# A change to a kernel

A Trainium2 kernel in raw Bass. Each change is traced through the code before it is run; then its result is given, and at the end why.

## The inputs

From the reference program:

~~~python
kernel_name = 'mk_adj_preln_d2_adj_r2_81eb5b'
_drawn_inputs = setup_inputs
def setup_inputs(seed: int=0):
    np.random.seed(seed)
    _w = jnp.asarray
    def _rec_inputs():
        import jax
        import jax.numpy as jnp
        _gk = jax.random.key(seed)
        x = -0.0005207 + 1.001 * jax.random.normal(jax.random.fold_in(_gk, 1), (8192, 128), jnp.float32)
        _w = (1.0 + jnp.arange(8192, dtype=jnp.float32)) ** (-0.5)
        _w = _w / _w.mean()
        _pij = jnp.clip(0.000488281 * _w[:, None] * _w[None, :], 0.0, 1.0)
        _a = jax.random.uniform(jax.random.fold_in(_gk, 2), (8192, 8192)) < _pij
        adj = _a.astype(jnp.int32)
        return (x, adj)
    x, adj = _rec_inputs()
    def _L0_gnn_setup():
        import jax, jax.numpy as jnp
        import numpy as np
        N = 4096
        D_IN = 128
        D_OUT = 128
        NEG_INF = -9000000000000000.0
        key = jax.random.key(seed)
        k1, k2, k3, k4 = jax.random.split(key, 4)
        node_features = jax.random.normal(k1, (N, D_IN), dtype=jnp.float32)
        adjacency_matrix = jax.random.randint(k2, (N, N), 0, 2, dtype=jnp.int32)
        W = jax.random.normal(k3, (D_OUT, D_IN), dtype=jnp.float32) / np.sqrt(D_IN)
        b_W = jnp.zeros((D_OUT,), dtype=jnp.float32)
        a_vec = jax.random.normal(k4, (2 * D_OUT,), dtype=jnp.float32) / np.sqrt(2 * D_OUT)
        b_a = jnp.zeros((1,), dtype=jnp.float32)
        return {'node_features': node_features, 'adjacency_matrix': adjacency_matrix, 'W': W, 'b_W': b_W, 'a_vec': a_vec, 'b_a': b_a}
    _L0_gnn_all = _L0_gnn_setup()
    _L0_gnn_in = {k: v for k, v in _L0_gnn_all.items() if k in ('W', 'b_W', 'a_vec', 'b_a')}
    del _L0_gnn_all
    def _L1_gnn_setup():
        import jax, jax.numpy as jnp
        import numpy as np
        N, F_IN, F_OUT = (4096, 128, 128)
        ALPHA = 0.2
        NEG = -9000000000000000.0
        key = jax.random.key(seed)
        k1, k2, k3, k4, k5 = jax.random.split(key, 5)
        h = jax.random.normal(k1, (N, F_IN), dtype=jnp.float32)
        adj = jax.random.randint(k2, (N, N), 0, 2, dtype=jnp.int32)
        W_w = jax.random.normal(k3, (F_IN, F_OUT), dtype=jnp.float32) / np.sqrt(F_IN)
        W_b = jax.random.normal(k4, (F_OUT,), dtype=jnp.float32) * 0.01
        a = jax.random.normal(k5, (2 * F_OUT, 1), dtype=jnp.float32) / np.sqrt(2 * F_OUT)
        return {'h': h, 'adj': adj, 'W_w': W_w, 'W_b': W_b, 'a': a}
    _L1_gnn_all = _L1_gnn_setup()
    _L1_gnn_in = {k: v for k, v in _L1_gnn_all.items() if k in ('W_w', 'W_b', 'a')}
    del _L1_gnn_all
    return {'x': x, 'adj': adj, 'L0_gnn_W': _L0_gnn_in['W'], 'L0_gnn_b_W': _L0_gnn_in['b_W'], 'L0_gnn_a_vec': _L0_gnn_in['a_vec'], 'L0_gnn_b_a': _L0_gnn_in['b_a'], 'L1_gnn_W_w': _L1_gnn_in['W_w'], 'L1_gnn_W_b': _L1_gnn_in['W_b'], 'L1_gnn_a': _L1_gnn_in['a']}
def setup_inputs(seed=0):
    import zlib
    import numpy as np
    out = dict(_drawn_inputs(seed))
    spreads = {'L0_gnn_b_W': (0.0, 0.1)}
    factors = {'L1_gnn_W_b': 6.954}
    for name, (base, spread) in spreads.items():
        noise = np.random.default_rng([zlib.crc32(name.encode()), seed]).standard_normal(out[name].shape)
        drawn = base * np.exp(spread * noise) if base else spread * noise
        out[name] = jnp.asarray(drawn.astype(out[name].dtype))
    for name, factor in factors.items():
        out[name] = (out[name] * factor).astype(out[name].dtype)
    return out
~~~

## The kernel

This version passes the check below. Parts that the changes do not touch are left out, as marked.

~~~python
import concourse.bass as bass
from concourse import mybir
from contextlib import ExitStack
import math
NODES = 8192
DIM = 128
LAYERS = 2
EPS = 1e-5
TILE = 128
TILES = NODES // TILE
ONE, POS_T, NEG_S = DIM, DIM + 1, DIM + 2
EXT = DIM + 3
# ... lines 13 to 18 left out
WORDS = NODES // PLANES
BANK = 512
QUARTERS = 4
QCOLS = NODES // QUARTERS
# ... lines 23 to 33 left out
X_GROUPS = TILES // X_GROUP
NODE_ROUNDS = 7
class EdgeList:
    def __init__(self, ident, tile, part, parts, cap, groups, chunks, base):
# ... lines 38 to 43 stand in the diff
        parts = 8 if t == 0 else 2 if t < 4 else 1
        cap = 48 if t == 0 else 32 if t < 8 else 24 if t < 20 else 16
        groups = 0 if t == 0 else 16 if t < 8 else 8
        mean = EDGES_PER_ROW * NODES * (math.sqrt(t + 1) - math.sqrt(t)) / math.sqrt(TILES) / parts
        chunks = math.ceil((mean + MARGIN * math.sqrt(mean)) / TILE)
        for part in range(parts):
            lists.append(EdgeList(len(lists), t, part, parts, cap, groups, chunks, base))
# ... lines 51 to 56 stand in the diff
MAX_PICKS = max(e.cap * e.chunks for e in LISTS)
class Unit:
    def __init__(self, tile, lists, first, last):
        self.tile, self.lists, self.first, self.last = tile, lists, first, last
def plan_rounds():
    heavy, light = list(range(12)), list(range(12, TILES))
    order = light[-10:]
    rest = light[:-10]
    for i in range(12):
        order += [heavy[i]] + rest[3 * i:3 * i + 3]
    order += rest[36:]
    extract = {}
    for k, t in enumerate(order):
        if t:
            extract.setdefault(k + 1, []).extend(OF_TILE[t])
        else:
            for v, e in enumerate(OF_TILE[0]):
                extract.setdefault(k + 3 + 4 * v, []).append(e)
    n = 0
    for k in sorted(extract):
        extract[k].sort(key=lambda e: e.tile == 0)
        for e in extract[k]:
            e.order, e.round = n, k
            n += 1
    units = []
    for t in range(TILES):
        if t == 0:
            units += [Unit(0, [e], i == 0, i == len(OF_TILE[0]) - 1) for i, e in enumerate(OF_TILE[0])]
        else:
            units.append(Unit(t, OF_TILE[t], True, True))
    waiting = sorted(units, key=lambda u: u.lists[-1].order)
    sums, k, budget = {}, NODE_ROUNDS + 1, 0
# ... lines 89 to 95 stand in the diff
                break
            if k < TILES and budget < min(size, 14):
                break
            budget -= size
            lists += len(u.lists)
            sums.setdefault(k, []).append(waiting.pop(0))
        k += 1
    return order, extract, units, sums, k
ORDER, EXTRACT, UNITS, SUMS, ROUNDS = plan_rounds()
TURN_0 = ORDER.index(0)
SUM_ORDER = [[u for k in range(ROUNDS) for u in SUMS.get(k, [])], UNITS]
FIRST_UNIT = [0, len(UNITS)]
U_OF = [{id(u): n for n, u in enumerate(us)} for us in SUM_ORDER]
FINISHED = [[u.tile for u in us if u.last] for us in SUM_ORDER]
F_OF = [{t: n for n, t in enumerate(ts)} for ts in FINISHED]
G_OF = []
for _us in SUM_ORDER:
    _n = len(G_OF) * len(LISTS)
    G_OF.append({e.id: _n + i for i, e in enumerate(e for u in _us for e in u.lists)})
GATHERED, SUMMED, _done, _slots = [{}, {}], [{}, {}], 0, [0] * LIST_SLOTS
for _l, _us in enumerate(SUM_ORDER):
    for _u in _us:
        for _e in _u.lists:
            _done += _e.chunks
            _slots[G_OF[_l][_e.id] % LIST_SLOTS] += _e.chunks
            SUMMED[_l][_e.id] = _done
            GATHERED[_l][_e.id] = _slots[G_OF[_l][_e.id] % LIST_SLOTS]
IN_ORDER = [[e for u in us for e in u.lists] for us in SUM_ORDER]
BY_G = IN_ORDER[0] + IN_ORDER[1]
KEPT = [sum(not e.groups and e.order <= n for e in LISTS) for n in range(len(LISTS))]
PARTIAL_OF = [{id(u): sum(not (v.first and v.last) for v in SUM_ORDER[l][:n]) + l * len(OF_TILE[0])
# ... lines 127 to 133 stand in the diff
    st_dram = [nc.dram_tensor(f"t_and_neg_s_{l}", (2, NODES), F32, kind="Internal").ap() for l in range(LAYERS)]
    x1_dram = nc.dram_tensor("x_after_layer_0", (NODES, DIM), F32, kind="Internal").ap()
    with ExitStack() as ctx:
        def sb(name, shape, dt):
            return ctx.enter_context(nc.sbuf_tensor(name, shape, dt))
# ... lines 139 to 142 left out
        adj_sb = sb("adj_sb", [128, ADJ_SLOTS, HCOLS], I32)
        sign_bytes, gathered_bytes = 2 * NODES, LIST_SLOTS * MAX_CHUNKS * TABLE * 4
        work = sb("work", [128, sign_bytes + gathered_bytes], FP8)
        sign = work[:, 0:sign_bytes].rearrange("p (s c) -> p s c", s=2)
        gathered = work[:, sign_bytes:sign_bytes + gathered_bytes].bitcast(F32).rearrange("p (s c d) -> p s c d", s=LIST_SLOTS, d=TABLE)
        member = sb("member", [128, CHUNKS * TILE], FP8)
# ... lines 149 to 152 left out
        found = sb("found", [128, 2, MAX_CAP], F32)
        found_i = sb("found_i", [128, 2, MAX_CAP], I32)
        word_i = sb("word_i", [128, 2, MAX_CAP], I32)
        bits = sb("bits", [128, 2, MAX_CAP * PLANES], I32)
        column = sb("column", [128, 2, MAX_CAP * PLANES], F32)
# ... lines 158 to 164 stand in the diff
        rank = sb("rank", [128, 2, MAX_CHUNKS], F32)
        at_rank = sb("at_rank", [128, 2, MAX_PICKS], F32)
        chosen_sum = sb("chosen_sum", [128, 2, MAX_CHUNKS], F32)
        source = sb("source", [128, CHUNKS], I32)
        row_of = sb("row_of", [128, CHUNKS], F32)
        degree = sb("degree", [128, len(LISTS)], F32)
        tile_degree = sb("tile_degree", [128, 2, 1], F32)
        true_degree = sb("true_degree", [128, QUARTERS * TILES], F32)
        overfull = sb("overfull", [128, len(LISTS)], F32)
# ... lines 174 to 196 left out
        ident_h = sb("ident_h", [128, PLANES, 128], F16)
        averager = sb("averager", [128, 128], F32)
        minus_half = sb("minus_half", [128, 1], F32)
        before = sb("before", [128, 2, 128], F32)
        count_h = sb("count_h", [128, MAX_CHUNKS * TILE], F16)
        word_part = sb("word_part", [128, WORDS], F16)
        bit_word = sb("bit_word", [128, PLANES], I32)
        plane_col = sb("plane_col", [128, PLANES], F32)
        count_s = sb("count_s", [128, MAX_CAP], F32)
# ... lines 206 to 220 left out
        degrees = sb("degrees", [128, 2], F32)
# ... lines 222 to 224 left out
        use_general = sb("use_general", [128, 1], I32)
# ... lines 226 to 234 left out
        cast_done, pack_done, words_kept = sem("cast_done"), sem("pack_done"), sem("words_kept")
        tops_done, degree_known, offset_ready, split_ready, member_ready, list_turned, list_ready = \
            sem("tops_done"), sem("degree_known"), sem("offset_ready"), sem("split_ready"), sem("member_ready"), \
            sem("list_turned"), sem("list_ready")
# ... lines 239 to 245 left out
        s_spread, z_done, leaky_done, prob_done, lone_done, weighted, chunk_summed = \
            sem("s_spread"), sem("z_done"), sem("leaky_done"), sem("prob_done"), sem("lone_done"), sem("weighted"), sem("chunk_summed")
# ... lines 248 to 255 left out
        units_in = [SUMS, {k: [u] for k, u in enumerate(UNITS)}]
        def tiles_of(units):
            return [u.tile for u in units if u.last]
        def lists_of(units):
            return [e for u in units for e in u.lists]
        def finish_index(l, t):
            return TILES * l + F_OF[l][t]
        def node_index(l, t):
            return t if l == 0 else TILES + F_OF[0][t]
# ... lines 265 to 274 left out
        def store_x_new(eng, l, t):
            n = finish_index(l, t)
            eng.wait_ge(x_done, n + 1)
            eng.dma_start(x_dst[l][t * TILE:(t + 1) * TILE, :], x_new[:, n % 4, :]).then_inc(x_stored[n % 4], 16)
        def store_table(eng, l, t):
            m = node_index(l, t)
# ... lines 281 to 288 left out
        def _(sp):
# ... lines 290 to 300 left out
            for k, t in enumerate(ORDER):
                for h in range(HALVES):
                    n = HALVES * k + h
                    if n >= ADJ_SLOTS:
                        sp.wait_ge(cast_done, QUARTERS // HALVES * (n - ADJ_SLOTS + 1))
# ... lines 306 to 316 left out
        def _(pool):
# ... lines 318 to 357 left out
            def node_sums(l, t):
# ... lines 359 to 365 left out
                else:
                    pool.wait_ge(summed_h, m)
                    pool.tensor_tensor(h_sum[:], h_sum[:], ext[:, m % EXT_SLOTS, 0:DIM], ALU.add).then_inc(summed_h, 1)
                pool.tensor_copy(nat_v[:, :, t:t + 1], ext[:, m % EXT_SLOTS, POS_T:NEG_S + 1].rearrange("p (c o) -> p c o", o=1)) \
                    .then_inc(st_kept, 1)
            def gather(l, e):
                g = G_OF[l][e.id]
                pool.wait_ge(list_ready, e.order + 1)
                if g >= LIST_SLOTS:
                    pool.wait_ge(chunk_summed, SUMMED[(g - LIST_SLOTS) // len(LISTS)][BY_G[g - LIST_SLOTS].id])
# ... lines 376 to 379 left out
            for k in range(ROUNDS + 1):
# ... lines 381 to 390 left out
                for t in tiles_of(SUMS.get(k - 1, [])):
                    power(node_index(1, t))
                for e in lists_of(SUMS.get(k + 1, [])):
                    gather(0, e)
            for t in tiles_of(SUMS.get(ROUNDS - 1, [])):
# ... lines 396 to 400 left out
        def _(pe):
# ... lines 402 to 413 left out
            def pack(k, q):
                pe.wait_ge(cast_done, QUARTERS * k + q + 1)
                if q == 0:
                    if k:
                        before_it = ORDER[k - 1]
                        if before_it:
                            pe.wait_ge(tops_done, max(e.order for e in OF_TILE[before_it]) + 1 - KEPT[max(e.order for e in OF_TILE[before_it])])
# ... lines 421 to 425 left out
                for b in range(PLANES // QUARTERS * q, PLANES // QUARTERS * (q + 1)):
                    for h in range(2):
                        first = WORDS * b + BANK * h
                        mm = pe.matmul(packed[:, BANK * h:BANK * (h + 1)], ident_h[:, b, :], sign[:, k % 2, first:first + BANK],
                                       start=False, stop=(b == PLANES - 1), skip_group_check=True)
                mm.then_inc(pack_done, 1)
            def offsets(e):
                pe.wait_ge(degree_known, e.order + 1)
                if e.order:
                    pe.wait_ge(list_ready, e.order)
                pe.matmul(ps_list[:, 0:1], before[:, 0, :], degree[:, e.id:e.id + 1], start=True, stop=True)
                pe.matmul(ps_list[:, 1:2], before[:, 1, :], degree[:, e.id:e.id + 1], start=True, stop=True).then_inc(offset_ready, 1)
            def turn_list(e):
                pe.wait_ge(split_ready, e.order + 1)
                pe.wait_ge(member_ready, e.order + 1)
                width, p = SEL_C + e.cap, e.order % 2
# ... lines 442 to 447 left out
                mm.then_inc(list_turned, 1)
            def spread_s(l, units):
                lists = lists_of(units)
                if not lists:
                    return
                first = G_OF[l][lists[0].id]
                pe.wait_ge(s_ready, l + 1)
                if first:
                    pe.wait_ge(z_done, first)
                for e in lists:
                    g = G_OF[l][e.id]
                    for c in range(e.chunks):
                        col = MAX_CHUNKS * (g % LIST_SLOTS) + c
                        for part in range(3):
                            mm = pe.matmul(ps_s[:, col:col + 1], member[:, TILE * (e.base + c):TILE * (e.base + c + 1)],
                                           s_parts[:, e.tile, part:part + 1], start=(part == 0), stop=(part == 2), skip_group_check=True)
                    mm.then_inc(s_spread, 1)
            def wait_bank(n):
                l = n // len(UNITS)
                u = SUM_ORDER[l][n % len(UNITS)]
                if u.first and u.last:
                    pe.wait_ge(x_done, finish_index(l, u.tile) + 1)
                else:
                    pe.wait_ge(part_done, PARTIAL_OF[l][id(u)] + 1)
            def sum_unit(l, u):
                n = FIRST_UNIT[l] + U_OF[l][id(u)]
                if n >= 2:
                    wait_bank(n - 2)
                to = acc[n % 2][:, 0:DIM + 1]
                if u.last:
                    pe.wait_ge(lone_done, finish_index(l, u.tile) + 1)
                    pe.wait_ge(mean_kept, l + 1)
                    pe.matmul(to, lone[:, finish_index(l, u.tile) % 2, :], mean_row[:], start=True, stop=False, skip_group_check=True)
                for e in u.lists:
                    g = G_OF[l][e.id]
                    pe.wait_ge(rows_gathered[g % LIST_SLOTS], 16 * GATHERED[l][e.id])
                    for c in range(e.chunks):
                        w = SUMMED[l][e.id] - e.chunks + c
                        pe.wait_ge(weighted, w + 1)
                        pe.matmul(to, weights[:, w % WEIGHT_SLOTS, :], gathered[:, g % LIST_SLOTS, c, 0:DIM + 1],
                                  start=(not u.last and e is u.lists[0] and c == 0), stop=(e is u.lists[-1] and c == e.chunks - 1),
                                  skip_group_check=True).then_inc(chunk_summed, 1)
# ... lines 490 to 505 left out
            for k in range(ROUNDS + 1):
                units, fresh = SUMS.get(k, []), [node_index(1, t) for t in tiles_of(SUMS.get(k - 1, []))]
                lists = EXTRACT.get(k, [])
                if k < NODE_ROUNDS:
# ... lines 510 to 512 left out
                    for q in range(QUARTERS):
                        for m in ms[len(ms) * q // QUARTERS:len(ms) * (q + 1) // QUARTERS]:
# ... lines 515 to 518 left out
                    for e in lists:
                        offsets(e)
                        turn_list(e)
                    continue
                if k == NODE_ROUNDS:
# ... lines 524 to 541 stand in the diff
                        turn(m)
# ... lines 543 to 548 stand in the diff
            close_nodes(1)
            pe.wait_ge(broken_known, 1)
            pe.wait_ge(mean_kept, 2)
            pe.matmul(ps_t[:, 0:n_flags], averager[:], broken[:], start=True, stop=True).then_inc(broken_counted, 1)
            spread_s(1, UNITS[:1])
            for i, u in enumerate(UNITS):
                spread_s(1, UNITS[i + 1:i + 2])
                sum_unit(1, u)
        @block.scalar
        def _(act):
            def cast(k, q):
                n = HALVES * k + q // 2
                act.wait_ge(adj_loaded[n % ADJ_SLOTS], 16 * (n // ADJ_SLOTS + 1))
                if k >= 2:
                    act.wait_ge(pack_done, QUARTERS * (k - 2) + q + 1)
                t, part = ORDER[k], q % 2
                nc.scalar.activation(sign[:, k % 2, QCOLS * q:QCOLS * (q + 1)], adj_sb[:, n % ADJ_SLOTS, QCOLS * part:QCOLS * (part + 1)],
                                     ACT.Relu, saturate=False, accum_out=true_degree[:, QUARTERS * t + q:QUARTERS * t + q + 1]).then_inc(cast_done, 1)
            def keep_words():
                act.wait_ge(pack_done, QUARTERS * (TURN_0 + 1))
                nc.scalar.copy(words_0[:], packed[:]).then_inc(words_kept, 1)
            def copy_turned(m):
                act.wait_ge(turned, m + 1)
                if m >= 2:
                    act.wait_ge(projected, m - 1)
                nc.scalar.copy(centred_t[:, m % 2, :], ps_t[:, 0:DIM]).then_inc(copied, 1)
# ... lines 575 to 578 left out
            def exp(l, e):
                g = G_OF[l][e.id]
                act.wait_ge(leaky_done, g + 1)
                if g >= LIST_SLOTS:
                    act.wait_ge(weighted, SUMMED[(g - LIST_SLOTS) // len(LISTS)][BY_G[g - LIST_SLOTS].id])
                nc.scalar.activation(prob[:, g % LIST_SLOTS, 0:e.chunks], leaky[:, g % LIST_SLOTS, 0:e.chunks], ACT.Exp).then_inc(prob_done, 1)
            def node_0(m):
                if m == 0:
                    copy_turned(0)
                if m + 1 < TILES:
                    copy_turned(m + 1)
                    if (m + 1) % X_GROUP == X_GROUP - 1 and (m + 1) // X_GROUP + X_SLOTS < X_GROUPS:
# ... lines 591 to 596 stand in the diff
                    ms = NODES_OF_ROUND[k]
# ... lines 598 to 627 stand in the diff
                exp(1, e)
        @block.vector
        def _(dve):
            steps = [0]
            def step(ins):
                steps[0] += 1
                ins.then_inc(dve_steps, 1)
                return steps[0]
            def settle(n=None):
                dve.wait_ge(dve_steps, steps[0] if n is None else n)
# ... lines 638 to 651 left out
            def node_centre(m):
# ... lines 653 to 659 left out
                nc.vector.tensor_scalar(var_eps[:, m % 2, :], mean_var[:, m % 2, 1:2], EPS, None, ALU.add).then_inc(var_done, 1)
            def node_ext(m):
# ... lines 662 to 667 left out
                nc.vector.scalar_tensor_tensor(out=ext[:, m % EXT_SLOTS, :], in0=ps_h[:, 0:EXT], scalar=rstd[:, m % 2, 0:1],
                                               in1=bias[m // TILES][:], op0=ALU.mult, op1=ALU.add).then_inc(ext_done, 1)
# ... lines 670 to 677 left out
            for l in range(LAYERS):
# ... lines 679 to 683 left out
                step(nc.vector.tensor_scalar(b_wide[l][:], ident[:], 0.0, b_raw[l][:, 0:1], ALU.mult, ALU.add))
            settle()
# ... lines 686 to 695 left out
            settle()
            for l in range(LAYERS):
                step(nc.vector.tensor_scalar(bias[l][:, ONE:ONE + 1], bias[l][:, ONE:ONE + 1], 1.0, None, ALU.add))
            nc.vector.tensor_tensor(bias[0][:, NEG_S:NEG_S + 1], bias[0][:, NEG_S:NEG_S + 1], b_a_sb[:], ALU.subtract) \
                .then_inc(setup_dve, 1)
            settle()
            dve.wait_ge(setup_dve, LAYERS + 1)
            dve.wait_ge(constants, N_CONST)
            def group_tops(e):
# ... lines 705 to 712 stand in the diff
                    ins = nc.vector.max(out=slots[:, e.order % 2, 8 * i:8 * (i + 1)], in_=packed[:, first:WORDS:stride])
                    if i == e.groups - 1:
                        ins.then_inc(tops_done, 1)
                    else:
                        step(ins)
            def largest_of(out, start, other, rounds):
                at = start
                for r in range(rounds):
                    best = step(nc.vector.max(out=out[:, 8 * r:8 * (r + 1)], in_=at))
                    if r < rounds - 1:
# ... lines 723 to 725 left out
                        settle()
                        at = to
            def word_tops(e):
                p = e.order % 2
                if e.groups:
                    dve.wait_ge(tops_done, e.order + 1 - KEPT[e.order])
                    settle()
                    n = 8 * e.groups
# ... lines 734 to 741 stand in the diff
                p = e.order % 2
                settle()
                step(nc.vector.tensor_scalar(found_i[:, p, 0:e.cap], found[:, p, 0:e.cap], float(WORDS), None, ALU.mult))
            def read_word(e):
                p = e.order % 2
                settle()
                step(nc.vector.tensor_scalar(word_i[:, p, 0:e.cap], found_i[:, p, 0:e.cap], WORDS - 1, None, ALU.bitwise_and))
            def wide(tile, e):
                return tile[:, e.order % 2, 0:e.cap * PLANES].rearrange("p (s b) -> p s b", b=PLANES)
            def read_bits(e):
                p, shape = e.order % 2, [128, e.cap, PLANES]
                step(nc.vector.tensor_tensor(wide(bits, e), found_i[:, p, 0:e.cap].unsqueeze(2).to_broadcast(shape),
                                             bit_word[:].unsqueeze(1).to_broadcast(shape), ALU.bitwise_and))
            def read_columns(e):
                p, shape = e.order % 2, [128, e.cap, PLANES]
                settle(steps[0] - 1)
                step(nc.vector.tensor_tensor(wide(column, e), word_i[:, p, 0:e.cap].unsqueeze(2).to_broadcast(shape),
                                             plane_col[:].unsqueeze(1).to_broadcast(shape), ALU.add))
            def edge_keys(e):
                p, n = e.order % 2, e.cap * PLANES
                settle()
                step(nc.vector.scalar_tensor_tensor(out=keys[:, p, 0:n], in0=bits[:, p, 0:n], scalar=0.0, in1=column[:, p, 0:n],
                                                    op0=ALU.not_equal, op1=ALU.mult))
            def edge_tops(e):
# ... lines 766 to 783 stand in the diff
                begin = step(nc.vector.tensor_scalar(begun[:, p, 0:n], count_h[:, 0:n], row_list[:, p, 0:1], None, ALU.is_ge, saturate=False))
                dve.wait_ge(dve_steps, high)
                nc.vector.tensor_tensor(list_lo[:, p, OFF_C:OFF_C + width], row_list[:, p, 0:width], list_hi[:, p, OFF_C:OFF_C + width],
                                        ALU.subtract).then_inc(split_ready, 1)
                dve.wait_ge(dve_steps, begin)
                nc.vector.scalar_tensor_tensor(out=member[:, TILE * e.base:TILE * e.base + n], in0=count_h[:, 0:n],
                                               scalar=row_list[:, p, 1:2], in1=begun[:, p, 0:n], op0=ALU.is_lt, op1=ALU.mult, saturate=False) \
                    .then_inc(member_ready, 1)
                step(nc.vector.tensor_scalar(overfull[:, e.id:e.id + 1], row_list[:, p, 1:2], float(-n), None, ALU.add))
            def choose_sources(e):
                p, c, width = e.order % 2, e.chunks, SEL_C + e.cap
                lists = ps_list[:, 0:width * c].rearrange("p (c w) -> p c w", w=width)
                shape = [128, c, e.cap]
                flat = at_rank[:, p, 0:c * e.cap].rearrange("p (c s) -> p c s", s=e.cap)
                dve.wait_ge(list_turned, e.order + 1)
                step(nc.vector.tensor_tensor(rank[:, p, 0:c], place[:, 0:c], lists[:, :, OFF_C:OFF_C + 1].rearrange("p c o -> p (c o)"),
                                             ALU.subtract))
                step(nc.vector.tensor_copy(row_of[:, e.base:e.base + c], lists[:, :, ROW_C:ROW_C + 1].rearrange("p c o -> p (c o)")))
                settle(steps[0] - 1)
                step(nc.vector.tensor_tensor(flat, count_s[:, 0:e.cap].unsqueeze(1).to_broadcast(shape),
                                             rank[:, p, 0:c].unsqueeze(2).to_broadcast(shape), ALU.is_equal))
                settle()
                step(nc.vector.tensor_tensor(flat, flat, lists[:, :, SEL_C:width], ALU.mult))
                settle()
                step(nc.vector.tensor_reduce(chosen_sum[:, p, 0:c], flat, AX.X, ALU.add))
                settle()
                nc.vector.tensor_scalar(source[:, e.base:e.base + c], chosen_sum[:, p, 0:c], -1.0, 0.0, ALU.add, ALU.max) \
                    .then_inc(list_ready, 1)
            def add_s_and_t(l, e):
                g = G_OF[l][e.id]
                slot = g % LIST_SLOTS
                dve.wait_ge(rows_gathered[slot], 16 * GATHERED[l][e.id])
                if g >= LIST_SLOTS:
                    dve.wait_ge(leaky_done, g - LIST_SLOTS + 1)
                nc.vector.tensor_tensor(z[:, slot, 0:e.chunks], ps_s[:, MAX_CHUNKS * slot:MAX_CHUNKS * slot + e.chunks],
                                        gathered[:, slot, 0:e.chunks, POS_T:POS_T + 1].rearrange("p c o -> p (c o)"), ALU.add) \
                    .then_inc(z_done, 1)
            def leak(l, e):
                g = G_OF[l][e.id]
                slot = g % LIST_SLOTS
                dve.wait_ge(z_done, g + 1)
                if g >= LIST_SLOTS:
                    dve.wait_ge(prob_done, g - LIST_SLOTS + 1)
                nc.vector.scalar_tensor_tensor(out=leaky[:, slot, 0:e.chunks], in0=z[:, slot, 0:e.chunks], scalar=LEAK,
                                               in1=z[:, slot, 0:e.chunks], op0=ALU.mult, op1=ALU.max).then_inc(leaky_done, 1)
            def mark_lone(l, u):
# ... lines 830 to 832 left out
                ids = [e.id for e in OF_TILE[u.tile]]
                of_tile = degree[:, ids[0]:ids[0] + 1]
                dve.wait_ge(degree_known, max(e.order for e in OF_TILE[u.tile]) + 1)
                if len(ids) > 1:
                    step(nc.vector.tensor_reduce(tile_degree[:, n % 2, :], degree[:, ids[0]:ids[-1] + 1], AX.X, ALU.add))
                    settle()
# ... lines 839 to 841 left out
                nc.vector.tensor_scalar(lone[:, n % 2, :], ident[:], of_tile, None, ALU.is_gt).then_inc(lone_done, 1)
            def weigh(l, e):
                g = G_OF[l][e.id]
                slot = g % LIST_SLOTS
                dve.wait_ge(prob_done, g + 1)
                dve.wait_ge(list_ready, e.order + 1)
                for c in range(e.chunks):
                    w = SUMMED[l][e.id] - e.chunks + c
                    if w >= WEIGHT_SLOTS:
                        dve.wait_ge(chunk_summed, w - WEIGHT_SLOTS + 1)
                    nc.vector.tensor_scalar(weights[:, w % WEIGHT_SLOTS, :], row_name[:], row_of[:, e.base + c:e.base + c + 1],
                                            prob[:, slot, c:c + 1], ALU.is_equal, ALU.mult).then_inc(weighted, 1)
            def add_part(l, u):
                n = FIRST_UNIT[l] + U_OF[l][id(u)]
                of = u.lists[-1]
                dve.wait_ge(chunk_summed, SUMMED[l][of.id])
                if u.first and u.last:
                    return
                here = acc[n % 2][:, 0:DIM + 1]
                if u.first:
                    nc.vector.tensor_copy(part_sum[:, 0, :], here).then_inc(part_done, 1)
                else:
                    dve.wait_ge(part_done, PARTIAL_OF[l][id(u)])
                    i = OF_TILE[0].index(of)
                    nc.vector.tensor_tensor(part_sum[:, i % 2, :], part_sum[:, 1 - i % 2, :], here, ALU.add).then_inc(part_done, 1)
            def whole(l, u):
                if u.first:
                    n = FIRST_UNIT[l] + U_OF[l][id(u)]
                    return acc[n % 2]
                return part_sum[:, (len(OF_TILE[u.tile]) - 1) % 2, :]
            def invert(l, u):
# ... lines 873 to 876 left out
                if not u.first:
                    dve.wait_ge(part_done, PARTIAL_OF[l][id(u)] + 1)
                nc.vector.reciprocal(rden[:, n % 2, :], whole(l, u)[:, DIM:DIM + 1]).then_inc(rden_done, 1)
            def finish(l, u):
# ... lines 881 to 888 left out
                ins = nc.vector.scalar_tensor_tensor(out=x_new[:, n % 4, :], in0=whole(l, u)[:, 0:DIM], scalar=rden[:, n % 2, :],
                                                     in1=x_old[:, n % 4, :], op0=ALU.mult, op1=ALU.add)
                ins.then_inc(x_done, 1)
            def keep_largest(l, k, values):
                step(nc.vector.tensor_reduce(largest[:, n_limits * l + k:n_limits * l + k + 1], values, AX.X, ALU.max,
                                             apply_absolute_value=True))
            def open_layer(l):
                dve.wait_ge(st_kept, TILES * (l + 1))
                t_all, neg_s = nat[:, 0:TILES], nat[:, TILES:2 * TILES]
                if l:
                    dve.wait_ge(s_spread, len(LISTS))
# ... lines 900 to 911 left out
                settle()
                nc.vector.tensor_copy(s_parts[:, :, 2], s_left[:, 1, :]).then_inc(s_ready, 1)
                dve.wait_ge(mean_ready, l + 1)
                nc.vector.tensor_copy(mean_row[:, 0:DIM], ps_t[:, 0:DIM]).then_inc(mean_kept, 1)
            def mark_broken():
# ... lines 917 to 923 stand in the diff
                settle()
                step(nc.vector.tensor_tensor(broken[:, 0:LAYERS * n_limits], largest[:], limit_row[:], ALU.is_gt))
                step(nc.vector.tensor_tensor(broken[:, n_flags - 2:n_flags - 1], degrees[:, 0:1], degrees[:, 1:2], ALU.not_equal))
                step(nc.vector.tensor_scalar(broken[:, n_flags - 1:n_flags], fullest[:], 0.0, None, ALU.is_gt))
                settle()
                dve.engine_nop().then_inc(broken_known, 1)
            def choose_path():
                dve.wait_ge(broken_counted, 1)
# ... lines 932 to 938 stand in the diff
                read_bits(e)
                read_columns(e)
# ... lines 941 to 948 stand in the diff
                if k < NODE_ROUNDS:
                    for e in lists:
                        group_tops(e)
# ... lines 952 to 957 left out
                    for e in lists:
                        rest_of(e)
                    continue
# ... lines 961 to 970 stand in the diff
                    word_tops(e)
                for m in fresh:
                    node_stats(m)
                for e in head:
                    read_words(e)
                for m in fresh:
                    node_mean(m)
                for e in head:
                    read_word(e)
                for m in fresh:
                    node_centre(m)
# ... lines 982 to 1005 stand in the diff
                    rest_of(e)
            open_layer(1)
            mark_broken()
            choose_path()
            def scores(u):
                dve.wait_ge(s_spread, G_OF[1][u.lists[-1].id] + 1)
                for e in u.lists:
                    add_s_and_t(1, e)
                for e in u.lists:
                    leak(1, e)
            scores(UNITS[0])
            for i, u in enumerate(UNITS):
# ... lines 1018 to 1020 left out
                for e in u.lists:
                    weigh(1, e)
# ... lines 1023 to 1050 left out
            def step(ins):
                done[0] += 1
                assert done[0] <= steps
                ins.then_inc(counter, 1)
                eng.wait_ge(counter, base + done[0])
                eng.nop(nofuse=True)
# ... lines 1057 to 1138 left out
        def _(dve):
            node_steps, row_steps = 5, 7
            with dve.If(dve.value_load(use_general[0:1, 0:1]) > 0):
                for l in range(LAYERS):
                    g = G[l]
                    with dve.Fori(0, TILES) as t:
# ... lines 1145 to 1151 left out
                        nc.vector.tensor_scalar(var_eps[:, 0, :], mean_var[:, 0, 1:2], EPS, None, ALU.add).then_inc(g.x_normal, 1)
# ... lines 1153 to 1166 left out
                    with dve.Fori(0, TILES) as t:
# ... lines 1168 to 1184 left out
                        nc.vector.scalar_tensor_tensor(out=x_new[:, 0, :], in0=acc[0][:, 0:DIM], scalar=row_scale,
                                                       in1=x_old[:, 0, :], op0=ALU.mult, op1=ALU.add).then_inc(g.x_done, 1)
# ... lines 1187 to 1189 left out
def kernel(**inputs):
# ... lines 1191 to 1196 left out
    for name in _INS:
        a = _np.ascontiguousarray(inputs[name])
        arrays[f"in_{name}_dram"] = a
        args.append(nc.dram_tensor(f"in_{name}_dram", a.shape, _mybir.dt.from_np(a.dtype), kind="ExternalInput").ap())
    args.append(nc.dram_tensor("out_0_dram", (NODES, DIM), _mybir.dt.float32, kind="ExternalOutput").ap())
# ... lines 1202 to 1204 left out
~~~

## The check

Each version is built for the chip and then run in the instruction-level simulator with its race detector on. The run must end, and the outputs must be finite and agree with the reference within bounds. A version can fail by a data race, a semaphore race, a deadlock, NaN or inf, wrong values, a read of memory that it has not written, or a refusal by the build. The simulator fills memory that was never written with NaN and refuses most reads of bytes that still belong to an earlier tile. The race detector takes semaphore waits and drains, with what follows from them, as order. Queue order serves between TensorE's matmuls and transposes, except in the row-tile case below; on another engine it does not order a compute instruction's write after an earlier compute instruction's read, whatever the distance. It also counts as data races, when nothing orders them, two engines on one PSUM bank and 32-partition quadrant, reads included; two matmuls from different row tiles of one tiling mode into one bank and quadrant; and two Pool instructions in which different Q7 cores both read or both write the same 16 partitions, the cores being counted from each operand's start partition. A wait on an engine's compute instruction covers its earlier compute instructions. Most reads of SBUF or PSUM bytes last written under another tensor's name are refused, padding included.

## Change 1, to the kernel above

~~~diff
--- before.py
+++ after.py
@@ -38,6 +38,7 @@
         self.id, self.tile, self.part, self.parts = ident, tile, part, parts
         self.cap, self.groups, self.chunks, self.base = cap, groups, chunks, base
         self.order = None
+        self.first = None
 def plan_lists():
     lists, base = [], 0
     for t in range(TILES):
@@ -51,6 +52,9 @@
             base += chunks
     return lists, base
 LISTS, CHUNKS = plan_lists()
+EDGE_SLOTS = 0
+for _e in LISTS:
+    _e.first, EDGE_SLOTS = EDGE_SLOTS, EDGE_SLOTS + _e.cap
 OF_TILE = [[e for e in LISTS if e.tile == t] for t in range(TILES)]
 MAX_CHUNKS = max(e.chunks for e in LISTS)
 MAX_CAP = max(e.cap for e in LISTS)
@@ -89,7 +93,7 @@
     while waiting:
         budget = min(budget + 7, 14)
         lists = 0
-        while waiting and waiting[0].lists[-1].round < k and lists + len(waiting[0].lists) <= 2:
+        while waiting and waiting[0].lists[-1].round + 1 < k and lists + len(waiting[0].lists) <= 2:
             u = waiting[0]
             size = sum(e.chunks for e in u.lists)
             if k < TILES and budget < size and lists:
@@ -127,7 +131,8 @@
                for n, u in enumerate(SUM_ORDER[l])} for l in range(LAYERS)]
 NODES_OF_ROUND = [list(range(TILES * k // NODE_ROUNDS, TILES * (k + 1) // NODE_ROUNDS)) for k in range(NODE_ROUNDS)]
 def gat_kernel(nc, x, adj, w_0, b_w_0, a_vec_0, b_a_0, w_1, b_w_1, a_1, out):
-    F32, F16, BF16, I32, FP8 = mybir.dt.float32, mybir.dt.float16, mybir.dt.bfloat16, mybir.dt.int32, mybir.dt.float8e4
+    F32, F16, BF16, I8, I32, FP8 = (mybir.dt.float32, mybir.dt.float16, mybir.dt.bfloat16, mybir.dt.int8, mybir.dt.int32,
+                                     mybir.dt.float8e4)
     ALU, ACT, AX = mybir.AluOpType, mybir.ActivationFunctionType, mybir.AxisListType
     ds = bass.ds
     table = [nc.dram_tensor(f"node_table_{l}", (NODES, TABLE), F32, kind="Internal").ap() for l in range(LAYERS)]
@@ -158,7 +163,7 @@
         keys = sb("keys", [128, 2, MAX_CAP * PLANES], F32)
         keys_b = column
         row_list = sb("row_list", [128, 2, 2 + MAX_CAP], F32)
-        is_edge = sb("is_edge", [128, 2, MAX_CAP], F32)
+        is_edge = sb("is_edge", [128, EDGE_SLOTS], I8)
         list_hi = sb("list_hi", [128, 2, SEL_C + MAX_CAP], BF16)
         list_lo = sb("list_lo", [128, 2, SEL_C + MAX_CAP], BF16)
         begun = sb("begun", [128, 2, MAX_CHUNKS * TILE], FP8)
@@ -524,18 +529,18 @@
                     close_nodes(0)
                 if k < TILES:
                     pack(k, 0)
-                spread_s(0, units)
+                for e in lists[:1]:
+                    if e.parts == 1:
+                        offsets(e)
                 if k < TILES:
                     pack(k, 1)
                 if fresh:
                     turn(fresh[0])
-                for e in lists[:1]:
-                    offsets(e)
                 if k < TILES:
                     pack(k, 2)
-                for u in units:
-                    sum_unit(0, u)
                 for e in lists[:1]:
+                    if e.parts > 1:
+                        offsets(e)
                     turn_list(e)
                 for i, m in enumerate(fresh):
                     if i:
@@ -543,6 +548,9 @@
                     project(m)
                 if k < TILES:
                     pack(k, 3)
+                spread_s(0, SUMS.get(k + 1, []))
+                for u in units:
+                    sum_unit(0, u)
                 for e in lists[1:]:
                     offsets(e)
                     turn_list(e)
@@ -591,6 +599,11 @@
                         load_x((m + 1) // X_GROUP + X_SLOTS)
                 if m:
                     store_table(act, 0, m - 1)
+            def cast_ahead(k, q):
+                if k + 1 < TILES:
+                    cast(k + 1, q)
+            for q in range(QUARTERS):
+                cast(0, q)
             for k in range(ROUNDS + 1):
                 units, fresh = SUMS.get(k, []), tiles_of(SUMS.get(k - 1, []))
                 if k < NODE_ROUNDS:
@@ -598,30 +611,26 @@
                     for q in range(QUARTERS):
                         for m in ms[len(ms) * q // QUARTERS:len(ms) * (q + 1) // QUARTERS]:
                             node_0(m)
-                        cast(k, q)
+                        cast_ahead(k, q)
                     continue
                 if k == NODE_ROUNDS:
                     store_table(act, 0, TILES - 1)
                 if k == TURN_0 + 1:
                     keep_words()
-                if k < TILES:
-                    cast(k, 0)
+                cast_ahead(k, 0)
+                for e in lists_of(units):
+                    exp(0, e)
+                cast_ahead(k, 1)
+                for t in fresh:
+                    store_x_new(act, 0, t)
+                for t in fresh:
+                    copy_turned(node_index(1, t))
+                cast_ahead(k, 2)
                 for t in tiles_of(SUMS.get(k - 2, [])):
                     store_table(act, 1, t)
-                if k < TILES:
-                    cast(k, 1)
-                for e in lists_of(units):
-                    exp(0, e)
-                for t in fresh:
-                    store_x_new(act, 0, t)
-                if k < TILES:
-                    cast(k, 2)
-                for t in fresh:
-                    copy_turned(node_index(1, t))
                 for t in tiles_of(SUMS.get(k, [])):
                     load_x_old(act, 0, t)
-                if k < TILES:
-                    cast(k, 3)
+                cast_ahead(k, 3)
             for t in tiles_of(SUMS.get(ROUNDS - 1, [])):
                 store_table(act, 1, t)
             for e in IN_ORDER[1]:
@@ -705,8 +714,6 @@
                 if not e.groups:
                     return
                 dve.wait_ge(pack_done, QUARTERS * (ORDER.index(e.tile) + 1))
-                if e.order >= 2:
-                    dve.wait_ge(list_ready, e.order - 1)
                 stride = e.groups * e.parts
                 for i in range(e.groups):
                     first = e.parts * i + e.part
@@ -734,8 +741,6 @@
                     largest_of(found[:, p, 0:e.cap], slots[:, p, 0:n], [slots_b[:, p, 0:n], slots[:, p, 0:n]], e.cap // 8)
                 else:
                     dve.wait_ge(words_kept, 1)
-                    if e.order >= 2:
-                        dve.wait_ge(list_ready, e.order - 1)
                     n = WORDS // e.parts
                     largest_of(found[:, p, 0:e.cap], words_0[:, e.part:WORDS:e.parts], [slots_b[:, p, 0:n], slots[:, p, 0:n]], e.cap // 8)
             def read_words(e):
@@ -766,18 +771,27 @@
                 p, n = e.order % 2, e.cap * PLANES
                 settle()
                 largest_of(row_list[:, p, 2:2 + e.cap], keys[:, p, 0:n], [keys_b[:, p, 0:n], keys[:, p, 0:n]], e.cap // 8)
+            def know_degree(e):
+                if e.parts > 1:
+                    return
+                dve.wait_ge(cast_done, QUARTERS * (ORDER.index(e.tile) + 1))
+                nc.vector.tensor_reduce(degree[:, e.id:e.id + 1], true_degree[:, QUARTERS * e.tile:QUARTERS * (e.tile + 1)], AX.X, ALU.add) \
+                    .then_inc(degree_known, 1)
             def count_edges(e):
-                p = e.order % 2
+                p, found_in = e.order % 2, is_edge[:, e.first:e.first + e.cap]
                 settle()
-                step(nc.vector.tensor_scalar(is_edge[:, p, 0:e.cap], row_list[:, p, 2:2 + e.cap], 0.0, None, ALU.is_gt))
-                settle()
-                nc.vector.tensor_reduce(degree[:, e.id:e.id + 1], is_edge[:, p, 0:e.cap], AX.X, ALU.add).then_inc(degree_known, 1)
+                step(nc.vector.tensor_scalar(found_in, row_list[:, p, 2:2 + e.cap], 0.0, None, ALU.is_gt))
+                if e.parts > 1:
+                    settle()
+                    nc.vector.tensor_reduce(degree[:, e.id:e.id + 1], found_in, AX.X, ALU.add).then_inc(degree_known, 1)
             def keep_offsets(e):
                 p = e.order % 2
                 dve.wait_ge(offset_ready, e.order + 1)
                 return step(nc.vector.tensor_copy(row_list[:, p, 0:2], ps_list[:, 0:2]))
             def spread_rows(e):
                 p, n, width = e.order % 2, e.chunks * TILE, 2 + e.cap
+                if e.order >= 2:
+                    dve.wait_ge(list_turned, e.order - 1)
                 kept = keep_offsets(e)
                 dve.wait_ge(dve_steps, kept)
                 high = step(nc.vector.tensor_copy(list_hi[:, p, OFF_C:OFF_C + width], row_list[:, p, 0:width]))
@@ -917,7 +931,7 @@
                 for l in range(LAYERS):
                     for k in range(n_limits):
                         step(nc.vector.memset(limit_row[:, n_limits * l + k:n_limits * l + k + 1], LIMITS[k]))
-                step(nc.vector.tensor_reduce(degrees[:, 0:1], degree[:], AX.X, ALU.add))
+                step(nc.vector.tensor_reduce(degrees[:, 0:1], is_edge[:], AX.X, ALU.add))
                 dve.wait_ge(cast_done, QUARTERS * TILES)
                 step(nc.vector.tensor_reduce(degrees[:, 1:2], true_degree[:], AX.X, ALU.add))
                 step(nc.vector.tensor_reduce(fullest[:], overfull[:], AX.X, ALU.max))
@@ -932,7 +946,7 @@
                 step(nc.vector.tensor_reduce(verdict[:], ps_t[:, 0:n_flags], AX.X, ALU.max))
                 settle()
                 nc.vector.tensor_scalar(use_general[:], verdict[:], 0.0, None, ALU.is_gt).then_inc(path_known, 1)
-            def rest_of(e):
+            def find_edges(e):
                 word_tops(e)
                 read_words(e)
                 read_word(e)
@@ -941,8 +955,16 @@
                 edge_keys(e)
                 edge_tops(e)
                 count_edges(e)
+            pending = []
+            def choose_pending():
+                while pending:
+                    choose_sources(pending.pop())
+            def rest_of(e):
+                know_degree(e)
+                choose_pending()
+                find_edges(e)
                 spread_rows(e)
-                choose_sources(e)
+                pending.append(e)
             for k in range(ROUNDS + 1):
                 units, done = SUMS.get(k, []), SUMS.get(k - 1, [])
                 lists, fresh = EXTRACT.get(k, []), [node_index(1, t) for t in tiles_of(done)]
@@ -961,10 +983,19 @@
                 if k == NODE_ROUNDS:
                     open_layer(0)
                 head = lists[:1]
+                for e in lists:
+                    group_tops(e)
+                for e in head:
+                    know_degree(e)
+                choose_pending()
+                if units:
+                    dve.wait_ge(s_spread, G_OF[0][lists_of(units)[-1].id] + 1)
+                for e in lists_of(units):
+                    add_s_and_t(0, e)
                 for u in done:
                     invert(0, u)
-                for e in lists:
-                    group_tops(e)
+                for e in lists_of(units):
+                    leak(0, e)
                 for u in done:
                     finish(0, u)
                 for e in head:
@@ -982,24 +1013,16 @@
                 for e in head:
                     read_bits(e)
                     read_columns(e)
-                if units:
-                    dve.wait_ge(s_spread, G_OF[0][lists_of(units)[-1].id] + 1)
-                for e in lists_of(units):
-                    add_s_and_t(0, e)
-                for e in head:
                     edge_keys(e)
-                for e in lists_of(units):
-                    leak(0, e)
-                for e in head:
                     edge_tops(e)
                     count_edges(e)
                 for u in units:
                     mark_lone(0, u)
-                    for e in u.lists:
-                        weigh(0, e)
                 for e in head:
                     spread_rows(e)
-                    choose_sources(e)
+                    pending.append(e)
+                for e in lists_of(units):
+                    weigh(0, e)
                 for m in fresh:
                     node_ext(m)
                 for e in lists[1:]:
~~~

### Trace

1. Hunks in order.
 - `EdgeList.first` and `EDGE_SLOTS` give every list its own column range.
 - `plan_rounds`: a unit needs `round + 1 < k`, one round later than before.
 - `I8` is added; `is_edge` becomes int8 `[128, EDGE_SLOTS]`.
 - PE loop: `offsets` of a one-part head comes after pack 0, and of a many-part head after pack 2. `spread_s` runs for round k+1. `sum_unit` moves behind `project` and pack 3.
 - ACT: `cast` runs one tile ahead; exp, stores and copies are reordered.
 - DVE: two `list_ready` waits leave `group_tops` and `word_tops`. `know_degree` is new, `count_edges` is split, and `spread_rows` waits on `list_turned`.
 - `mark_broken` sums `is_edge`. `choose_sources` is deferred through `pending`. Scores move to the start of the round, and `weigh` moves after `spread_rows`.

2. `is_edge` size: 8*48 + 6*32 + 4*32 + 12*24 + 44*16 = 384+192+128+288+704 = 1696 bytes, against 2*48*4 = 384. Growth is 1312 bytes; the total cannot be formed from the printed lines. The operands are an int8 SBUF output of `tensor_scalar` with 0/1 values, and int8 inputs reduced into F32. Every list writes its own `e.cap` columns, so the full read in `mark_broken` finds all 1696 written. Closed.

3. Does `degree_known` still count in list order? A one-part list increments in `know_degree`, a many-part list in `count_edges`. Tile 0 sits at turn 10, so its parts fall in rounds 13, 17, ..., 41. Tiles 1 to 3 have both parts in rounds 15, 19 and 23. No round holds more than two lists. The head increments before `rest_of(lists[1])`, so value `e.order + 1` means list e. The value comes from `true_degree` after `cast_done` 4*(index+1), which covers the four accumulator outputs. Closed.

4. Removed `list_ready` waits: what orders the reuse of `slots`, `found`, `keys` and `row_list` with parity `order % 2`? The earlier accesses are DVE's own, followed by `settle()` or `dve.wait_ge(dve_steps, kept)`. The un-stepped `list_lo` and `member` instructions precede the `overfull` step, and a wait on that step covers them. PE's read of `list_hi`/`list_lo` of list e-2 is covered by `dve.wait_ge(list_turned, e.order - 1)`. Closed.

5. `ps_list` with deferred choosing: `offsets(e)` waits `list_ready >= e.order`, which only `choose_sources(e-1)` gives. DVE runs `choose_pending()` before `spread_rows` of the next head, and in `rest_of` before `find_edges`. PE turned list e-1 in an earlier place. A list of round 6 is chosen at the start of round 7, and the list of round 64 in round 65, which exists because its unit needs k >= 66. No cycle, and no read during a PE write.

6. `gather` in Pool round k-1 for a unit of round k: its lists have rounds up to k-2, chosen at the latest in DVE round k-1. That is consistent with `pool.wait_ge(list_ready, e.order + 1)`.

7. `spread_s(0, SUMS.get(k + 1, []))` waits `z_done >= first`, all lists through round k. DVE does these early in round k. It writes `ps_s` only afterwards, and DVE reads only after `s_spread` of the round's last list. First use is PE round 7 for round 8, after `s_ready`; `open_layer(0)` opens DVE round 7. `member` of those lists was waited for in `turn_list`. Closed.

8. ACT ahead casts: `cast(k+1, q)` waits `pack_done >= 4(k-1)+q+1`, issued by PE in round k-1. Packs of round k find their casts in ACT round k-1. `exp` needs `leaky_done`, now given early in the DVE round. Whether SP waits for anything else between adjacency loads is left out (306 to 316). The printed lines close no cycle.

9. PE against DVE in one round is the next place. New DVE order: finish, edge search, `mark_lone`, `spread_rows(head)`, `weigh(units)`, `node_ext(fresh)`. New PE order: packs, offsets, `turn_list`, then for each fresh m `project(m)`, pack 3, `spread_s`, `sum_unit`. Before, `sum_unit` stood in front of `project`. Can `project` wait for something behind `weigh`?

10. `node_ext` reads `ps_h[:, 0:EXT]` with no slot index, so one buffer holds the projection. `project(m)` writes it, and must come after `node_ext(m-1)` has read it. Its body is left out, but the passing kernel could not be free of a PSUM race without such an order; `ext_done` is the increment that carries it. With one fresh node, m-1 belongs to an earlier round and nothing is wrong. With two, `project(fresh[1])` needs `node_ext(fresh[0])` of the same round.

11. Do rounds have two fresh nodes? The first ten turns are tiles 54 to 63. With about 4 edges per row, the mean per list is 4096*(sqrt(t+1)-sqrt(t)), about 257 to 277, which makes about 3 chunks. Round 8 has budget 7: two units fit (3+3, budget 1). Round 9 has budget 8: two more, from lists of rounds up to 7. So round 9 has two fresh nodes and two units of about 6 chunks. If the margin makes 4 chunks, round 8 takes one unit, and rounds 9 and 10 take two each, so round 10 has two fresh and 8 chunks.

12. `weigh` in round 9 makes w = 6..11, each with `dve.wait_ge(chunk_summed, w - WEIGHT_SLOTS + 1)` if w >= WEIGHT_SLOTS. PE has summed the 6 chunks of round 8. The last one needs 12 - WEIGHT_SLOTS <= 6. With fewer than 6 slots:
 - DVE stands in `weigh` for a sum of round 9;
 - PE stands in `project(fresh[1])`, before `sum_unit`, for `ext_done` of `fresh[0]`;
 - that `node_ext` stands behind `weigh`.
 This is a closed cycle.

13. Later rounds ask for more. The budget recovers to 14, and lighter tiles near t=20 have about 4 or 5 chunks each, so two such units make 8 to 10. A two-list tile such as tile 1 has about 8 per part, roughly 16, and a round of two small units may precede it (14-6+7, capped at 14). So if such a round also has two fresh nodes, 8 slots could still close the cycle, and about 10 to 16 would be needed for safety. `WEIGHT_SLOTS` is left out. In the old order PE summed before projecting, so any slot count passed.

14. Other waits on this path: `wait_bank(n-2)` needs `x_done` of an earlier round's unit, finished near the round's start. Second-list `offsets` come after the sums, and DVE reaches them after `node_ext`. `mark_lone` precedes `weigh`. None adds a fault.

15. Weighing: races, counts and the deferred list hand-over close on printed waits. The one open place is the reversal of `project` against `sum_unit` while `node_ext` stays behind `weigh`. It hangs unless the weight ring holds all the chunks of a round with two fresh nodes. The int8 choice for `is_edge` is compatible with scarce SBUF and a small ring, but does not prove it. The forecast is a deadlock at the first round with two fresh nodes and more chunks than slots; a large hidden ring would let it pass.

Verdict before the run: it deadlocks (chance of passing: 42 in 100).

### Result

The version passed the check. It also gave the right result on a Trainium2 chip.

## Why change 1 passed

A near version deadlocked:

~~~text
DeadlockException: Deadlock detected!
simulate(): machine quiescent with 37 timeline(s) still parked — deadlock:
  core 0 I-12282: parked on SemWait { wait: SyncWait { sync_type: semaphore, id: 145, ant_name: Some("leaky_done"), wait_mode: sem_ge_imm, wait_value: Some(12), wait_reg: None }, receive_overhead_ns: 4 }
  core 0 I-131: parked on SemWait { wait: SyncWait { sync_type: semaphore, id: 111, ant_name: Some("cast_done"), wait_mode: sem_ge_imm, wait_value: Some(66), wait_reg: None }, receive_overhead_ns: 0 }
[cut]
~~~

From that version to this one:

~~~diff
--- before.py
+++ after.py
@@ -715,6 +715,4 @@
                     return
                 dve.wait_ge(pack_done, QUARTERS * (ORDER.index(e.tile) + 1))
-                if e.order >= 2:
-                    dve.wait_ge(list_ready, e.order - 1)
                 stride = e.groups * e.parts
                 for i in range(e.groups):
@@ -744,6 +742,4 @@
                 else:
                     dve.wait_ge(words_kept, 1)
-                    if e.order >= 2:
-                        dve.wait_ge(list_ready, e.order - 1)
                     n = WORDS // e.parts
                     largest_of(found[:, p, 0:e.cap], words_0[:, e.part:WORDS:e.parts], [slots_b[:, p, 0:n], slots[:, p, 0:n]], e.cap // 8)
@@ -795,4 +791,6 @@
             def spread_rows(e):
                 p, n, width = e.order % 2, e.chunks * TILE, 2 + e.cap
+                if e.order >= 2:
+                    dve.wait_ge(list_turned, e.order - 1)
                 kept = keep_offsets(e)
                 dve.wait_ge(dve_steps, kept)
~~~

`choose_sources` now lags one list in `pending`, so any `list_ready` wait placed before `choose_pending()` may ask for the increment that call would make. The main loop runs `group_tops` on all of a round's lists first. The near version kept `dve.wait_ge(list_ready, e.order - 1)` there.

In round 15, tile 1 brings orders 14 and 15. Order 15 waits for 14, but list 13 is still pending, so the count is 13. The message fits: ACT has made `cast(16, 0)`, hence `cast_done` 65, and `exp` of g 11 needs `leaky_done` 12, which DVE gives only after `choose_pending()`. The wait for 66 is likely SP's.

This version drops that wait. Reuse of `slots` stays ordered by the `settle()` calls after its reads. PE's reads of `list_hi` and `list_lo` are ordered by `dve.wait_ge(list_turned, e.order + 1)` in `choose_sources` of the previous list, already run. The new wait in `spread_rows` is therefore implied. The `word_tops` wait, also dropped, could have been met, since `choose_pending()` precedes it. The deciding rule, that a queue cannot pass its own unmet wait, comes from the code and the message.

The trace in hindsight. Steps 9 to 13 built the deadlock on an order in `project` and a value of `WEIGHT_SLOTS` that nothing printed gives. Step 12 itself says "With fewer than 6 slots", and step 13 says `WEIGHT_SLOTS` is left out. A conditional was turned into the forecast. The run shows that this cycle does not close here, not whether the slots or `project` prevent it.

Step 4 asked of the removed waits only what they protected, never whether they could be met under the deferral. Taking `for e in lists: group_tops(e)` before `choose_pending()` in round 15 would have shown why the one in `group_tops` had to go. It also credits the new `list_turned` wait with PE's reads, which an earlier wait already covers. The counts in steps 3 and 11 stand: with 3 chunks per early list they put g 11 first in round 15.

To carry over. When a producer is deferred by one item on an in-order queue, compare every wait on its semaphore ahead of the deferred call with the count reached there, in a round with two items. Then check that any removed wait's protection survives elsewhere.
